# A change to a kernel

A Trainium2 kernel in Tile for eight cores. Each change is traced through the code before it is run; then its result is given, and at the end why.

## The inputs

From the reference program:

~~~python
kernel_name = 'mk_macaron_d1_jaxref_r8_b293f8'
~~~

The reference program's inputs, by name, type and shape, before any split over the cores:

~~~text
L0_attn_x: bfloat16 [2, 2048, 128]
L0_attn_rope_cos: bfloat16 [508, 4]
L0_attn_rope_sin: bfloat16 [508, 4]
L0_attn_wq: bfloat16 [128, 128]
L0_attn_wk: bfloat16 [128, 128]
L0_attn_wv: bfloat16 [128, 128]
L0_attn_wo: bfloat16 [128, 128]
L0_attn_q_norm_w: bfloat16 [8]
L0_attn_k_norm_w: bfloat16 [8]
L0_ffn_gate_w: bfloat16 [8, 128]
L0_ffn_w_gate: bfloat16 [8, 128, 176]
L0_ffn_w_up: bfloat16 [8, 128, 176]
L0_ffn_w_down: bfloat16 [8, 176, 128]
L0_ffn_sw_gate: bfloat16 [128, 176]
L0_ffn_sw_up: bfloat16 [128, 176]
L0_ffn_sw_down: bfloat16 [176, 128]
L0_ffn_shared_gate_w: bfloat16 [1, 128]
~~~

## The kernel

This version passes the check below. Lines that stand in the diff are not repeated here, as marked.

~~~python
import math
import numpy as np
import ml_dtypes
import concourse.tile as tile
import concourse.bass as bass
from concourse import mybir
A = mybir.ActivationFunctionType
O = mybir.AluOpType
AX = mybir.AxisListType
BF = mybir.dt.bfloat16
F16 = mybir.dt.float16
F32 = mybir.dt.float32
I32 = mybir.dt.int32
GROUPS = [list(range(8))]
NCH = 13
SHIFT = 50.0
def input_shard_spec():
    return {}
def _selector():
    s = np.zeros((9, NCH * 128), np.float32)
    for i in range(1584):
        s[i // 176, i] = 1.0
    return s.astype(ml_dtypes.bfloat16)
def _rope_pad():
    t = np.zeros((64, 8), np.float32)
    t[:, 0:4] = 1.0
    return t.astype(ml_dtypes.bfloat16)
class Kern:
    def __init__(self, tc, ins, outs, cp, wp, pp):
# ... lines 30 to 37 stand in the diff
        pid = nc.sync.partition_id()
        for h in range(2):
            xb = cp.tile([128, 2, 128], BF, name=f"xb{h}")
            x = ins["L0_attn_x"]
            nc.sync.dma_start(out=xb[0:64, 0, :], in_=x[h, bass.ds(pid * 64, 64), :])
# ... lines 43 to 50 stand in the diff
        self.id16 = cp.tile([128, 128], F16, name="id16")
        nc.vector.tensor_copy(self.id16[:], self.id32[:])
        self.idb = cp.tile([128, 128], BF, name="idb")
        nc.vector.tensor_copy(self.idb[:], self.id32[:])
        gw = self.gw = cp.tile([9, 128], BF, name="gw")
        nc.scalar.dma_start(out=gw[0:8, :], in_=ins["L0_ffn_gate_w"][:, :])
        nc.scalar.dma_start(out=gw[8:9, :], in_=ins["L0_ffn_shared_gate_w"][:, :])
        self.wg = cp.tile([128, NCH * 128], BF, name="wg")
        self.wu = cp.tile([128, NCH * 128], BF, name="wu")
        for w, a, b in ((self.wg, "L0_ffn_w_gate", "L0_ffn_sw_gate"), (self.wu, "L0_ffn_w_up", "L0_ffn_sw_up")):
# ... lines 61 to 69 stand in the diff
        nc.scalar.dma_start(out=self.wd[0:48, 12, :], in_=ins["L0_ffn_sw_down"][128:176, :])
        wraw = self.wraw = cp.tile([128, 4, 128], BF, name="wraw")
        for i, n in enumerate(("wq", "wk", "wv", "wo")):
            (nc.sync if i % 2 else nc.scalar).dma_start(out=wraw[:, i, :], in_=ins["L0_attn_" + n][:, :])
        nw = cp.tile([128, 2, 8], BF, name="nw")
        for i, n in enumerate(("q_norm_w", "k_norm_w")):
            nc.gpsimd.dma_start(out=nw[:, i, :], in_=ins["L0_attn_" + n][:].unsqueeze(0).broadcast_to([128, 8]))
        dram = self.nc.dram_tensor("rope_tab", [512, 8], BF)
        padt = self.nc.inline_tensor(_rope_pad(), name="rope_pad")
        nc.gpsimd.dma_start(out=dram[0:4, :], in_=padt[0:4, :])
        nc.gpsimd.dma_start(out=dram[4:512, 0:4], in_=ins["L0_attn_rope_cos"][:, :])
        nc.gpsimd.dma_start(out=dram[4:512, 4:8], in_=ins["L0_attn_rope_sin"][:, :])
        pidg = nc.gpsimd.partition_id()
        rb = cp.tile([128, 8], BF, name="rb")
        nc.gpsimd.dma_start(out=rb[0:64, :], in_=padt[:, :])
        nc.gpsimd.dma_start(out=rb[64:128, :], in_=dram[bass.ds(pidg * 64, 64), :])
        self.cos = cp.tile([128, 8], F32, name="cos")
        self.sin = cp.tile([128, 8], F32, name="sin")
        c4 = self.cos[:].rearrange("p (d two) -> p d two", two=2)
        s4 = self.sin[:].rearrange("p (d two) -> p d two", two=2)
        for i in range(2):
            nc.gpsimd.tensor_copy(c4[:, :, i], rb[:, 0:4])
        nc.gpsimd.tensor_scalar(s4[:, :, 0], rb[:, 4:8], -1.0, None, op0=O.mult)
        nc.gpsimd.tensor_copy(s4[:, :, 1], rb[:, 4:8])
        self.wqk = cp.tile([128, 2, 16, 8], F32, name="wqk")
        nc.vector.tensor_scalar(self.wqk[:, 0], nw[:, 0:1, :].broadcast_to([128, 16, 8]), 1.0 / math.sqrt(8.0), None, op0=O.mult)
        nc.vector.tensor_copy(self.wqk[:, 1], nw[:, 1:2, :].broadcast_to([128, 16, 8]))
        self.qtok, self.ktok, self.vown, self.kall, self.vall, self.kown = [], [], [], [], [], []
        for h in range(2):
            q = cp.tile([128, 2, 4, 4, 32], F16, name=f"qtok{h}")
            k = cp.tile([128, 2, 2, 4, 32], F16, name=f"ktok{h}")
            v = cp.tile([128, 2, 16, 9], F16, name=f"vown{h}")
            nc.gpsimd.memset(q[:], 0.0)
            nc.gpsimd.memset(k[:], 0.0)
            nc.gpsimd.memset(k[:, :, :, :, 16], 1.0)
            nc.gpsimd.memset(v[:, :, :, 8], 1.0)
            self.qtok.append(q)
            self.ktok.append(k)
            self.vown.append(v)
# ... lines 109 to 115 stand in the diff
        pt = self.ps("m", [128, 9], BF, "pt_gw")
        nc.tensor.transpose(pt[:], gw[:], self.idb[0:9, 0:9])
        self.gwT = cp.tile([128, 9], BF, name="gwT")
        nc.vector.tensor_copy(self.gwT[:, 0:8], pt[:, 0:8])
        nc.vector.tensor_scalar(self.gwT[:, 8:9], pt[:, 8:9], 0.5, None, op0=O.mult)
    def prep_weights(self):
        nc, cp, wraw = self.nc, self.cp, self.wraw
        pw = self.ps("m", [128, 4, 128], BF, "pt_w")
        for i in range(4):
# ... lines 125 to 141 stand in the diff
        st = wp.tile([128, 2, 6], F32, name=pre + "_st", tag="ln_st", bufs=2)
        mv = wp.tile([128, 2, 2], F32, name=pre + "_mv", tag="ln_mv", bufs=2)
        for j in range(2):
# ... lines 145 to 153 stand in the diff
                nc.vector.tensor_scalar(hi[:, j, :], x[:, j, :], mv[:, j, 0:1], rs[:, j:j + 1], op0=O.subtract, op1=O.mult)
            return hi, None
        xn = wp.tile([128, 2, 128], F32, name=pre + "_xn", tag="ln_xn", bufs=2)
        for j in range(2):
            nc.vector.tensor_scalar(xn[:, j, :], x[:, j, :], mv[:, j, 0:1], rs[:, j:j + 1], op0=O.subtract, op1=O.mult)
        nc.vector.tensor_copy(hi[:], xn[:])
# ... lines 160 to 311 stand in the diff
        with self.tc.collective(replica_groups=GROUPS, shared_outs=[self.kall[h][:], self.vall[h][:]], sems=2) as cc:
            sk, sv = cc.sems
            n = cc.remote_dma_broadcast_einops(self.kall[h][:].rearrange("p r t k -> p r (t k)"), self.kown[h][:].rearrange("p t k -> p (t k)"), remote_sem=sk, repeat="R p f -> S p R f")
# ... lines 315 to 373 stand in the diff
        qT = self.qt[h, hg]
        S = [self.ps("S", [128, 2, 512], F32, f"S{h}{hg}{r}{sp}") for sp in range(2)]
# ... lines 376 to 461 stand in the diff
~~~

## The check

Each version is built for the chip and then run in the instruction-level simulator with its race detector on. The run must end, and the outputs must be finite and agree with the reference within bounds. A version can fail by a data race, a semaphore race, a deadlock, NaN or inf, wrong values, a read of memory that it has not written, or a refusal by the build. The simulator fills memory that was never written with NaN and refuses most reads of bytes that still belong to an earlier tile. Tile gives a tile its slot at its first write; tiles of one tag take their slots in the order in which the code first writes them, while other ready work may be reordered; a deadlock over slots is found when the kernel is built.

## Change 1, to the kernel above

~~~diff
--- before.py
+++ after.py
@@ -30,8 +30,20 @@
         self.tc, self.nc, self.ins, self.out = tc, tc.nc, ins, outs[0]
         self.cp, self.wp, self.pp = cp, wp, pp
     def ps(self, tag, shape, dt, name):
-        bufs = {"S": 3, "m": 1}[tag]
-        return self.pp.tile(shape, dt, name=name, tag=tag, bufs=bufs)
+        if tag == "S":
+            return self.pp.tile(shape, dt, name=name, tag=tag, bufs=3)
+        self.mi = (self.mi + 1) % 2
+        t, o = self.bank1, 256 * self.mi
+        ap = t[0:shape[0], o:o + 256]
+        if dt != F32:
+            ap = ap.bitcast(dt)
+        n = math.prod(shape[1:])
+        ap = ap[:, 0:n]
+        if len(shape) == 3:
+            ap = ap.rearrange("p (a b) -> p a b", a=shape[1])
+        elif len(shape) == 4:
+            ap = ap.rearrange("p (a b c) -> p a b c", a=shape[1], b=shape[2])
+        return ap
     def consts(self):
         nc, cp, ins = self.nc, self.cp, self.ins
         self.x0 = []
@@ -43,8 +55,12 @@
             nc.sync.dma_start(out=xb[64:128, 0, :], in_=x[h, bass.ds(pid * 64 + 1536, 64), :])
             nc.sync.dma_start(out=xb[:, 1, :], in_=x[h, bass.ds(pid * 128 + 512, 128), :])
             self.x0.append(xb)
-        ones = cp.tile([128, 128], F32, name="ones")
+        ones = self.ones = cp.tile([128, 128], F32, name="ones")
         nc.gpsimd.memset(ones[:], 1.0)
+        self.mhalf = cp.tile([128, 64], F32, name="mhalf")
+        nc.gpsimd.memset(self.mhalf[:], -0.5)
+        warm = cp.tile([128, 1], F32, name="warm")
+        nc.scalar.activation(warm[:], ones[:, 0:1], A.Silu)
         self.id32 = cp.tile([128, 128], F32, name="id32")
         nc.gpsimd.affine_select(out=self.id32[:], in_=ones[:], compare_op=O.is_equal, fill=0.0, base=0,
                                 pattern=[[-1, 128]], channel_multiplier=1)
@@ -61,9 +77,10 @@
             eng = nc.scalar if w is self.wg else nc.sync
             eng.dma_start(out=w[:, 0:1408].rearrange("p (e i) -> p e i", e=8), in_=ins[a].rearrange("e h i -> h e i"))
             eng.dma_start(out=w[:, 1408:1584], in_=ins[b][:, :])
-        self.sel = cp.tile([9, NCH * 128], BF, name="sel")
+        self.sel = cp.tile([128, NCH * 128], BF, name="sel")
+        nc.gpsimd.memset(self.sel[:], 0.0)
         selt = self.nc.inline_tensor(_selector(), name="selt")
-        nc.gpsimd.dma_start(out=self.sel[:], in_=selt[:, :])
+        nc.gpsimd.dma_start(out=self.sel[0:9, :], in_=selt[:, :])
         self.wd = cp.tile([128, NCH, 128], BF, name="wd")
         nc.sync.dma_start(out=self.wd[:, 0:11, :], in_=ins["L0_ffn_w_down"].rearrange("e i h -> (e i) h").rearrange("(c p) h -> p c h", p=128))
         nc.scalar.dma_start(out=self.wd[:, 11, :], in_=ins["L0_ffn_sw_down"][0:128, :])
@@ -109,7 +126,15 @@
             self.kown.append(cp.tile([128, 2, 256], F16, name=f"kown{h}"))
             self.kall.append(cp.tile([128, 8, 2, 256], F16, name=f"kall{h}"))
             self.vall.append(cp.tile([128, 8, 2 * 16 * 9], F16, name=f"vall{h}"))
-        self.pv = self.pp.tile([128, 256], F32, name="pv", tag="pv", bufs=1)
+        self.cTs = [cp.tile([128, 256], F16, name=f"cT{i}") for i in range(2)]
+        self.qz = [cp.tile([128, 4, 256], F16, name=f"qz{i}") for i in range(2)]
+        for z in self.cTs + self.qz:
+            nc.gpsimd.memset(z[:], 0.0)
+        self.nc_ = 0
+        self.mi = 0
+        self.bank0 = self.pp.tile([128, 512], F32, name="bank0", tag="bank0", bufs=1)
+        self.bank1 = self.pp.tile([128, 512], F32, name="bank1", tag="bank1", bufs=1)
+        self.pv = self.bank0[:, 0:256]
         nc.vector.memset(self.pv[:], 0.0)
     def prep_gate(self):
         nc, cp, gw = self.nc, self.cp, self.gw
@@ -125,17 +150,11 @@
             nc.tensor.transpose(pw[:, i, :], wraw[:, i, :], self.idb[:])
         self.wqkvo = cp.tile([128, 512], BF, name="wqkvo")
         nc.vector.tensor_copy(self.wqkvo[:], pw[:].rearrange("p a b -> p (a b)"))
-    def rsqrt(self, x, n, pre):
-        nc, wp = self.nc, self.wp
-        sh = wp.tile([128, n], I32, name=pre + "_sh", tag=f"rs_sh{n}", bufs=2)
-        nc.vector.tensor_scalar(sh[:], x.bitcast(I32), 1, None, op0=O.logical_shift_right)
-        y = wp.tile([128, n], F32, name=pre + "_y", tag=f"rs_y{n}", bufs=2)
-        nc.vector.tensor_scalar(y[:].bitcast(I32), sh[:], -1.0, float(0x5F3759DF), op0=O.mult, op1=O.add)
-        t = wp.tile([128, n], F32, name=pre + "_t", tag=f"rs_t{n}", bufs=2)
-        for _ in range(2):
-            nc.vector.tensor_tensor(t[:], y[:], y[:], op=O.mult)
-            nc.vector.scalar_tensor_tensor(t[:], x, -0.5, t[:], op0=O.mult, op1=O.mult)
-            nc.vector.scalar_tensor_tensor(y[:], t[:], 1.5, y[:], op0=O.add, op1=O.mult)
+    def rsqrt(self, x, scale, eps, n, pre):
+        v = self.wp.tile([128, n], F32, name=pre + "_rv", tag=f"rs_v{n}", bufs=2)
+        self.nc.vector.tensor_scalar(v[:], x, scale, eps, op0=O.mult, op1=O.add)
+        y = self.wp.tile([128, n], F32, name=pre + "_rs", tag=f"rs_y{n}", bufs=2)
+        self.nc.gpsimd.tensor_tensor(y[:], v[:], self.mhalf[:, 0:n], op=O.pow)
         return y
     def layernorm(self, x, pre, split):
         nc, wp = self.nc, self.wp
@@ -145,9 +164,7 @@
             nc.vector.bn_stats(st[:, j, :], x[:, j, :])
         for j in range(2):
             nc.vector.bn_aggr(mv[:, j, :], st[:, j, :])
-        ve = wp.tile([128, 2], F32, name=pre + "_ve", tag="ln_ve", bufs=2)
-        nc.vector.tensor_scalar(ve[:], mv[:, :, 1], 1e-5, None, op0=O.add)
-        rs = self.rsqrt(ve[:], 2, pre)
+        rs = self.rsqrt(mv[:, :, 1], 1.0, 1e-5, 2, pre)
         hi = wp.tile([128, 2, 128], F16, name=pre + "_hi", tag="ln_hi", bufs=2)
         if not split:
             for j in range(2):
@@ -160,152 +177,239 @@
         lo = wp.tile([128, 2, 128], F16, name=pre + "_lo", tag="ln_lo", bufs=2)
         nc.vector.tensor_tensor(lo[:], xn[:], hi[:], op=O.subtract)
         return hi, lo
-    def ffn(self, x, h, stage, bg, res):
-        nc, wp = self.nc, self.wp
-        pre = f"f{stage}{h}"
-        hi, lo = self.layernorm(x, pre, True)
-        yield
+    def ln_steps(self, x, pre, split, res):
+        nc, wp = self.nc, self.wp
+        g = nc.gpsimd
+        st = wp.tile([128, 2, 6], F32, name=pre + "_st", tag="ln_st", bufs=2)
+        mv = wp.tile([128, 2, 2], F32, name=pre + "_mv", tag="ln_mv", bufs=2)
+        for j in range(2):
+            nc.vector.bn_stats(st[:, j, :], x[:, j, :])
+        yield 0.5
+        for j in range(2):
+            nc.vector.bn_aggr(mv[:, j, :], st[:, j, :])
+        rs = self.rsqrt(mv[:, :, 1], 1.0, 1e-5, 2, pre)
+        yield 1.0
+        hi = wp.tile([128, 2, 128], F16, name=pre + "_hi", tag="ln_hi", bufs=2)
+        if not split:
+            for j in range(2):
+                nc.vector.tensor_scalar(hi[:, j, :], x[:, j, :], mv[:, j, 0:1], rs[:, j:j + 1], op0=O.subtract, op1=O.mult)
+            res.append((hi, None))
+            yield 0.5
+            return
+        xn = wp.tile([128, 2, 128], F32, name=pre + "_xn", tag="ln_xn", bufs=2)
+        for j in range(2):
+            nc.vector.tensor_scalar(xn[:, j, :], x[:, j, :], mv[:, j, 0:1], rs[:, j:j + 1], op0=O.subtract, op1=O.mult)
+        yield 0.5
+        nc.vector.tensor_copy(hi[:], xn[:])
+        lo = wp.tile([128, 2, 128], F16, name=pre + "_lo", tag="ln_lo", bufs=2)
+        g.tensor_tensor(lo[:], xn[:], hi[:], op=O.subtract)
+        res.append((hi, lo))
+        yield 1.0
+    def gating(self, lg, pre, bg):
+        nc, wp = self.nc, self.wp
+        e = nc.gpsimd if bg else nc.vector
+        t8 = wp.tile([128, 2, 8], F32, name=pre + "_t8", tag="f_t8", bufs=2)
+        for j in range(2):
+            nc.vector.max(t8[:, j, :], lg[:, j, 0:8])
+        yield 0.4
+        nb = wp.tile([128, 2], F32, name=pre + "_nb", tag="f_nb", bufs=2)
+        e.tensor_tensor(nb[:], t8[:, :, 0], t8[:, :, 1], op=O.add)
+        e.tensor_scalar(nb[:], nb[:], -0.5, None, op0=O.mult)
+        e.memset(t8[:, :, 2:8], 3.0e38)
+        yield 0.7 * bg
+        rp = wp.tile([128, 2, 8], F32, name=pre + "_rp", tag="f_rp", bufs=2)
+        for j in range(2):
+            nc.vector.match_replace(rp[:, j, :], t8[:, j, :], lg[:, j, 0:8], -3.0e38)
+        mk = wp.tile([128, 2, 9], F32, name=pre + "_mk", tag="f_mk", bufs=2)
+        nc.gpsimd.memset(mk[:], 1.0)
+        nc.vector.tensor_tensor(mk[:, :, 0:8], rp[:], lg[:, :, 0:8], op=O.not_equal)
+        th = wp.tile([128, 2, 9], F32, name=pre + "_th", tag="f_th", bufs=2)
+        for j in range(2):
+            nc.scalar.activation(th[:, j, 0:8], lg[:, j, 0:8], A.Tanh, bias=nb[:, j:j + 1], scale=1.0)
+        nc.scalar.activation(th[:, :, 8], lg[:, :, 8], A.Tanh)
+        yield 2.0 * bg
+        yield 2.0 * bg
+        c = wp.tile([128, 2, 9], F16, name=pre + "_c", tag="f_c", bufs=2)
+        nc.vector.scalar_tensor_tensor(c[:], th[:], 1.0, mk[:], op0=O.add, op1=O.mult)
+        yield 0.5
+        pc = self.ps("m", [9, 256], F16, pre + "_pc")
+        for j in range(2):
+            nc.tensor.transpose(pc[:, j * 128:(j + 1) * 128], c[:, j, :], self.id16[:])
+        self.cT = self.cTs[self.nc_ % 2]
+        self.nc_ += 1
+        nc.vector.tensor_copy(self.cT[0:9, :], pc[:])
+        yield 0.5
+    def ffn(self, x, y, pre, bg):
+        nc, wp = self.nc, self.wp
+        if bg:
+            res = []
+            yield from self.ln_steps(x, pre, True, res)
+            hi, lo = res[0]
+        else:
+            hi, lo = self.layernorm(x, pre, True)
         pt = self.ps("m", [128, 4, 128], F16, pre + "_pt")
         for j in range(2):
             nc.tensor.transpose(pt[:, j, :], hi[:, j, :], self.id16[:])
+        xT = wp.tile([128, 4, 128], F16, name=pre + "_xT", tag="f_xT", bufs=2)
+        if not bg:
+            nc.vector.tensor_copy(xT[:, 0:2], pt[:, 0:2])
         for j in range(2):
             nc.tensor.transpose(pt[:, 2 + j, :], lo[:, j, :], self.id16[:])
-        xT = wp.tile([128, 4, 128], F16, name=pre + "_xT", tag="f_xT", bufs=2)
-        nc.vector.tensor_copy(xT[:], pt[:])
+        nc.vector.tensor_copy(xT[:, (0 if bg else 2):4], pt[:, (0 if bg else 2):4])
         xhT = xT[:, 0:2, :].rearrange("p a b -> p (a b)")
-        yield
+        yield 0.4
         pl = self.ps("m", [128, 2, 16], F32, pre + "_pl")
         for j in range(2):
             nc.tensor.matmul(pl[:, j, 0:9], xT[:, j, :], self.gwT[:], start=True, stop=False)
             nc.tensor.matmul(pl[:, j, 0:9], xT[:, 2 + j, :], self.gwT[:], start=False, stop=True)
-        yield
         lg = wp.tile([128, 2, 9], F32, name=pre + "_lg", tag="f_lg", bufs=2)
         nc.vector.tensor_copy(lg[:], pl[:, :, 0:9])
-        t8 = wp.tile([128, 2, 8], F32, name=pre + "_t8", tag="f_t8", bufs=2)
-        for j in range(2):
-            nc.vector.max(t8[:, j, :], lg[:, j, 0:8])
-        nb = wp.tile([128, 2], F32, name=pre + "_nb", tag="f_nb", bufs=2)
-        nc.vector.tensor_tensor(nb[:], t8[:, :, 0], t8[:, :, 1], op=O.add)
-        nc.vector.tensor_scalar(nb[:], nb[:], -0.5, None, op0=O.mult)
-        nc.vector.memset(t8[:, :, 2:8], 3.0e38)
-        rp = wp.tile([128, 2, 8], F32, name=pre + "_rp", tag="f_rp", bufs=2)
-        for j in range(2):
-            nc.vector.match_replace(rp[:, j, :], t8[:, j, :], lg[:, j, 0:8], -3.0e38)
-        mk = wp.tile([128, 2, 9], F32, name=pre + "_mk", tag="f_mk", bufs=2)
-        nc.vector.memset(mk[:], 1.0)
-        nc.vector.tensor_tensor(mk[:, :, 0:8], rp[:], lg[:, :, 0:8], op=O.not_equal)
-        th = wp.tile([128, 2, 9], F32, name=pre + "_th", tag="f_th", bufs=2)
-        for j in range(2):
-            nc.scalar.activation(th[:, j, 0:8], lg[:, j, 0:8], A.Tanh, bias=nb[:, j:j + 1], scale=1.0)
-        nc.scalar.activation(th[:, :, 8], lg[:, :, 8], A.Tanh)
-        c = wp.tile([128, 2, 9], F16, name=pre + "_c", tag="f_c", bufs=2)
-        nc.vector.scalar_tensor_tensor(c[:], th[:], 1.0, mk[:], op0=O.add, op1=O.mult)
-        yield
-        yield
-        yield
-        pc = self.ps("m", [9, 256], F16, pre + "_pc")
-        for j in range(2):
-            nc.tensor.transpose(pc[:, j * 128:(j + 1) * 128], c[:, j, :], self.id16[:])
-        cT = wp.tile([9, 256], F16, name=pre + "_cT", tag="f_cT", bufs=2)
-        nc.vector.tensor_copy(cT[:], pc[:])
+        yield 0.3
+        yield from self.gating(lg, pre, bg)
+        cT = self.cT
         hh = wp.tile([128, NCH, 256], F16, name=pre + "_h", tag="f_h", bufs=2)
-        for cp0 in range(0, NCH, 2):
-            n = min(2, NCH - cp0)
-            rows = 128 if n == 2 else 48
-            yield
-            if not bg:
-                gu = self.ps("S", [128, 2, 512], F32, f"{pre}_gu{cp0}")
-                G, U = gu[:, 0, :], gu[:, 1, :]
-            else:
-                G = self.ps("m", [128, 512], F32, f"{pre}_g{cp0}")[:]
-            for i in range(n):
-                cc = cp0 + i
-                nc.tensor.matmul(G[0:rows, i * 256:(i + 1) * 256], self.wg[:, cc * 128:cc * 128 + rows], xhT, start=True, stop=True)
-            sg = wp.tile([128, 512], F16, name=f"{pre}_sg{cp0}", tag="f_sg", bufs=3)
-            nc.scalar.activation(sg[0:rows, 0:n * 256], G[0:rows, 0:n * 256], A.Silu)
-            yield
-            CB = self.ps("m", [128, 512], F32, f"{pre}_cb{cp0}")
-            for i in range(n):
-                cc = cp0 + i
-                nc.tensor.matmul(CB[0:rows, i * 256:(i + 1) * 256], self.sel[:, cc * 128:cc * 128 + rows], cT[:], start=True, stop=True)
-            sc = wp.tile([128, 512], F16, name=f"{pre}_sc{cp0}", tag="f_sc", bufs=3)
-            if bg:
-                nc.vector.tensor_tensor(sc[0:rows, 0:n * 256], CB[0:rows, 0:n * 256], sg[0:rows, 0:n * 256], op=O.mult)
-            else:
-                cs = wp.tile([128, 512], F16, name=f"{pre}_cs{cp0}", tag="f_cs", bufs=3)
-                nc.scalar.copy(cs[0:rows, 0:n * 256], CB[0:rows, 0:n * 256])
-                nc.vector.tensor_tensor(sc[0:rows, 0:n * 256], cs[0:rows, 0:n * 256], sg[0:rows, 0:n * 256], op=O.mult)
-            if bg:
-                yield
-                U = self.ps("m", [128, 512], F32, f"{pre}_u{cp0}")[:]
-            for i in range(n):
-                cc = cp0 + i
-                nc.tensor.matmul(U[0:rows, i * 256:(i + 1) * 256], self.wu[:, cc * 128:cc * 128 + rows], xhT, start=True, stop=True)
-            nc.vector.tensor_tensor(hh[0:rows, cp0:cp0 + n, :].rearrange("p a b -> p (a b)"), U[0:rows, 0:n * 256], sc[0:rows, 0:n * 256], op=O.mult)
-        yield
+        if bg:
+            for cc in range(NCH):
+                rows = 128 if cc < 12 else 48
+                ws = slice(cc * 128, cc * 128 + rows)
+                G = self.ps("m", [128, 256], F32, f"{pre}_g{cc}")
+                nc.tensor.matmul(G[0:rows, :], self.wg[:, ws], xhT, start=True, stop=True)
+                th = wp.tile([128, 256], F16, name=f"{pre}_th{cc}", tag="f_thb", bufs=3)
+                nc.scalar.activation(th[0:rows, :], G[0:rows, :], A.Tanh, scale=0.5)
+                CB = self.ps("m", [128, 256], F32, f"{pre}_cb{cc}")
+                nc.tensor.matmul(CB[0:rows, :], self.sel[:, ws], cT[:], start=True, stop=True)
+                yield 0.4
+                sg = wp.tile([128, 256], F16, name=f"{pre}_sg{cc}", tag="f_sgb", bufs=3)
+                nc.vector.scalar_tensor_tensor(sg[0:rows, :], th[0:rows, :], 1.0, G[0:rows, :], op0=O.add, op1=O.mult)
+                U = self.ps("m", [128, 256], F32, f"{pre}_u{cc}")
+                nc.tensor.matmul(U[0:rows, :], self.wu[:, ws], xhT, start=True, stop=True)
+                yield 0.4
+                sc = wp.tile([128, 256], F16, name=f"{pre}_sc{cc}", tag="f_scb", bufs=3)
+                nc.vector.tensor_tensor(sc[0:rows, :], CB[0:rows, :], sg[0:rows, :], op=O.mult)
+                nc.vector.tensor_tensor(hh[0:rows, cc, :], U[0:rows, :], sc[0:rows, :], op=O.mult)
+                yield 0.7
+        else:
+            for c0 in range(0, NCH, 4):
+                m = min(4, NCH - c0)
+                cs = wp.tile([128, 4, 256], F16, name=f"{pre}_cs{c0}", tag="f_cs", bufs=2)
+                for p0 in range(c0, c0 + m, 2):
+                    n = min(2, NCH - p0)
+                    rows = 128 if n == 2 else 48
+                    gu = self.ps("S", [128, 2, 512], F32, f"{pre}_gu{p0}")
+                    for a, w in ((0, self.wg), (1, self.wu)):
+                        for i in range(n):
+                            cc = p0 + i
+                            nc.tensor.matmul(gu[0:rows, a, i * 256:(i + 1) * 256], w[:, cc * 128:cc * 128 + rows], xhT, start=True, stop=True)
+                    sg = wp.tile([128, 512], F16, name=f"{pre}_sg{p0}", tag="f_sg", bufs=4)
+                    nc.scalar.activation(sg[0:rows, 0:n * 256], gu[0:rows, 0, 0:n * 256], A.Silu)
+                    hv = hh[0:rows, p0:p0 + n, :].rearrange("p a b -> p (a b)")
+                    nc.vector.tensor_tensor(hv, gu[0:rows, 1, 0:n * 256], sg[0:rows, 0:n * 256], op=O.mult)
+                    yield 0
+                rows = 128 if m == 4 else 48
+                CB = self.ps("S", [128, 2, 512], F32, f"{pre}_cb{c0}")
+                cv = CB[:].rearrange("p a b -> p (a b)")
+                for i in range(m):
+                    cc = c0 + i
+                    nc.tensor.matmul(cv[0:rows, i * 256:(i + 1) * 256], self.sel[:, cc * 128:cc * 128 + rows], cT[:], start=True, stop=True)
+                nc.scalar.copy(cs[0:rows, 0:m].rearrange("p a b -> p (a b)"), cv[0:rows, 0:m * 256])
+                hv = hh[0:rows, c0:c0 + m, :].rearrange("p a b -> p (a b)")
+                nc.vector.tensor_tensor(hv, hv, cs[0:rows, 0:m].rearrange("p a b -> p (a b)"), op=O.mult)
+                yield 0
         po = self.ps("m", [128, 2, 128], F32, pre + "_po")
+        k = 0.125 if bg else 0.25
         for j in range(2):
             for cc in range(NCH):
-                if cc == 7 or (j and not cc):
-                    yield
                 rows = 128 if cc < 12 else 48
                 nc.tensor.matmul(po[:, j, :], hh[0:rows, cc, j * 128:(j + 1) * 128], self.wd[0:rows, cc, :], start=(cc == 0), stop=(cc == NCH - 1))
-        y = self.cp.tile([128, 2, 128], F32 if stage == 1 else BF, name=pre + "_y")
-        nc.vector.scalar_tensor_tensor(y[:], po[:], 0.25, x[:], op0=O.mult, op1=O.add)
-        res.append(y)
-    def qkv(self, x, h):
+                if cc in (4, 9) or (cc == NCH - 1 and not j):
+                    yield 0.5 * bg
+        nc.vector.scalar_tensor_tensor(y, po[:], k, x[:], op0=O.mult, op1=O.add)
+        yield 0.4
+    def qkv(self, x, h, bg):
         nc, wp = self.nc, self.wp
         pre = f"a{h}"
-        hi, _ = self.layernorm(x, pre, False)
+        e = nc.gpsimd if bg else nc.vector
+        if bg:
+            res = []
+            yield from self.ln_steps(x, pre, False, res)
+            hi = res[0][0]
+        else:
+            hi, _ = self.layernorm(x, pre, False)
         pt = self.ps("m", [128, 2, 128], F16, pre + "_pt")
         for j in range(2):
             nc.tensor.transpose(pt[:, j, :], hi[:, j, :], self.id16[:])
         xT = wp.tile([128, 2, 128], F16, name=pre + "_xT", tag="a_xT", bufs=2)
         nc.vector.tensor_copy(xT[:], pt[:])
-        ps = self.ps("S", [128, 2, 512], F32, pre + "_qkv")
-        for j in range(2):
-            nc.tensor.matmul(ps[:, j, 0:384], xT[:, j, :], self.wqkvo[:, 0:384], start=True, stop=True)
-        nc.scalar.copy(self.vown[h][:, :, :, 0:8], ps[:, :, 256:384].rearrange("p j (h d) -> p j h d", d=8))
-        sq = wp.tile([128, 2, 256], F32, name=pre + "_sq", tag="a_sq", bufs=2)
-        nc.scalar.activation(sq[:], ps[:, :, 0:256], A.Square)
+        yield 0.4
+        sq = wp.tile([128, 2, 256], F32, name=pre + "_sq", tag="a_sq", bufs=1)
+        if bg:
+            raw = wp.tile([128, 2, 256], F32, name=pre + "_raw", tag="a_raw", bufs=1)
+            for j in range(2):
+                pj = self.ps("m", [128, 256], F32, f"{pre}_qk{j}")
+                nc.tensor.matmul(pj[:], xT[:, j, :], self.wqkvo[:, 0:256], start=True, stop=True)
+                nc.vector.tensor_copy(raw[:, j], pj[:])
+                yield 0.4
+            nc.gpsimd.tensor_tensor(sq[:], raw[:], raw[:], op=O.mult)
+            pv = self.ps("m", [128, 2, 128], F32, f"{pre}_v")
+            for j in range(2):
+                nc.tensor.matmul(pv[:, j], xT[:, j, :], self.wqkvo[:, 256:384], start=True, stop=True)
+            nc.vector.tensor_copy(self.vown[h][:, :, :, 0:8], pv[:].rearrange("p j (h d) -> p j h d", d=8))
+            yield 1.5
+            yield 1.5
+            src = raw
+        else:
+            ps = self.ps("S", [128, 2, 512], F32, pre + "_qkv")
+            for j in range(2):
+                nc.tensor.matmul(ps[:, j, 0:384], xT[:, j, :], self.wqkvo[:, 0:384], start=True, stop=True)
+            nc.scalar.activation(sq[:], ps[:, :, 0:256], A.Square)
+            nc.scalar.copy(self.vown[h][:, :, :, 0:8], ps[:, :, 256:384].rearrange("p j (h d) -> p j h d", d=8))
+            src = ps
         ss = wp.tile([128, 2, 32], F32, name=pre + "_ss", tag="a_ss", bufs=2)
         nc.vector.tensor_reduce(ss[:], sq[:].rearrange("p j (h d) -> p j h d", d=8), axis=AX.X, op=O.add)
-        nc.vector.tensor_scalar(ss[:], ss[:], 0.125, 1e-6, op0=O.mult, op1=O.add)
-        rs = self.rsqrt(ss[:].rearrange("p j h -> p (j h)"), 64, pre)
-        qn = wp.tile([128, 2, 32, 8], F32, name=pre + "_qn", tag="a_qn", bufs=2)
-        for j in range(2):
-            nc.vector.tensor_tensor(qn[:, j], ps[:, j, 0:256].rearrange("p (h d) -> p h d", d=8),
-                                    rs[:, j * 32:(j + 1) * 32].unsqueeze(2).broadcast_to([128, 32, 8]), op=O.mult)
-        w = self.wqk[:].rearrange("p a h d -> p (a h d)").unsqueeze(1).broadcast_to([128, 2, 256])
-        qf = qn[:].rearrange("p j h d -> p j (h d)")
-        nc.vector.tensor_tensor(qf, qf, w, op=O.mult)
-        t1 = wp.tile([128, 32, 8], F32, name=pre + "_t1", tag="a_t1", bufs=2)
-        t2 = wp.tile([128, 32, 8], F32, name=pre + "_t2", tag="a_t2", bufs=2)
-        nc.vector.tensor_tensor(t1[:], qn[:, 0], self.cos[:].unsqueeze(1).broadcast_to([128, 32, 8]), op=O.mult)
+        rs = self.rsqrt(ss[:].rearrange("p j h -> p (j h)"), 0.125, 1e-6, 64, pre)
+        yield 1.0
+        qn = wp.tile([128, 2, 32, 8], F32, name=pre + "_qn", tag="a_qn", bufs=1)
+        for j in range(2):
+            e.tensor_tensor(qn[:, j], src[:, j, 0:256].rearrange("p (h d) -> p h d", d=8),
+                            rs[:, j * 32:(j + 1) * 32].unsqueeze(2).broadcast_to([128, 32, 8]), op=O.mult)
+        w = self.wqk[:].rearrange("p a h d -> p (a h d)")
+        for j in range(2):
+            qf = qn[:, j].rearrange("p h d -> p (h d)")
+            e.tensor_tensor(qf, qf, w, op=O.mult)
+        t1 = wp.tile([128, 32, 8], F32, name=pre + "_t1", tag="a_t1", bufs=1)
+        t2 = wp.tile([128, 32, 8], F32, name=pre + "_t2", tag="a_t2", bufs=1)
+        e.tensor_tensor(t1[:], qn[:, 0], self.cos[:].unsqueeze(1).broadcast_to([128, 32, 8]), op=O.mult)
         for i in range(2):
-            nc.vector.tensor_tensor(t2[:, :, i::2], qn[:, 0, :, 1 - i::2], self.sin[:, i::2].unsqueeze(1).broadcast_to([128, 32, 4]), op=O.mult)
+            e.tensor_tensor(t2[:, :, i::2], qn[:, 0, :, 1 - i::2], self.sin[:, i::2].unsqueeze(1).broadcast_to([128, 32, 4]), op=O.mult)
         v5 = "p (a t g s) d -> p a t g (s d)"
         t1k, t2k = t1[:].rearrange(v5, a=2, t=2, g=4), t2[:].rearrange(v5, a=2, t=2, g=4)
         qk1 = qn[:, 1].rearrange(v5, a=2, t=2, g=4)
         nc.gpsimd.tensor_copy(self.ktok[h][:, 1, :, :, 0:16], qk1[:, 1])
-        nc.vector.tensor_tensor(self.ktok[h][:, 0, :, :, 0:16], t1k[:, 1], t2k[:, 1], op=O.add)
-        for hg in range(4):
-            t, s = divmod(hg, 2)
-            sl = slice(8 * s, 8 * s + 8)
-            nc.gpsimd.tensor_copy(self.qtok[h][:, 1, hg, :, sl], qk1[:, 0, t, :, sl])
-            nc.vector.tensor_tensor(self.qtok[h][:, 0, hg, :, sl], t1k[:, 0, t, :, sl], t2k[:, 0, t, :, sl], op=O.add)
+        e.tensor_tensor(self.ktok[h][:, 0, :, :, 0:16], t1k[:, 1], t2k[:, 1], op=O.add)
+        if bg:
+            for _ in range(8):
+                yield 1.6
         pk = self.ps("m", [128, 2, 256], F16, pre + "_pk")
         for t in range(2):
             for j in range(2):
                 nc.tensor.transpose(pk[:, t, j * 128:(j + 1) * 128], self.ktok[h][:, j, t].rearrange("p g c -> p (g c)"), self.id16[:])
         nc.vector.tensor_copy(self.kown[h][:], pk[:])
-    def qT(self, h, hgs, pre):
+        yield 0.4
+        self.exchange(h)
+        for hg in range(4):
+            t, s = divmod(hg, 2)
+            sl = slice(8 * s, 8 * s + 8)
+            nc.gpsimd.tensor_copy(self.qtok[h][:, 1, hg, :, sl], qk1[:, 0, t, :, sl])
+            e.tensor_tensor(self.qtok[h][:, 0, hg, :, sl], t1k[:, 0, t, :, sl], t2k[:, 0, t, :, sl], op=O.add)
+        if bg:
+            for _ in range(3):
+                yield 1.6
+    def qT(self, h, hg, name, pool, tag):
         nc = self.nc
-        pq = self.ps("m", [128, len(hgs), 256], F16, f"{pre}_pq")
-        for i, hg in enumerate(hgs):
-            for j in range(2):
-                nc.tensor.transpose(pq[:, i, j * 128:(j + 1) * 128], self.qtok[h][:, j, hg].rearrange("p g c -> p (g c)"), self.id16[:])
-        t = self.wp.tile([128, len(hgs), 256], F16, name=f"{pre}_qT", tag=f"qT{len(hgs)}", bufs=2 if len(hgs) > 1 else 8)
+        pq = self.ps("m", [128, 256], F16, f"{name}_pq")
+        for j in range(2):
+            nc.tensor.transpose(pq[:, j * 128:(j + 1) * 128], self.qtok[h][:, j, hg].rearrange("p g c -> p (g c)"), self.id16[:])
+        t = pool.tile([128, 256], F16, name=name, tag=tag, bufs=4)
         nc.vector.tensor_copy(t[:], pq[:])
         return t
     def exchange(self, h):
@@ -315,59 +419,62 @@
             m = cc.remote_dma_broadcast_einops(self.vall[h][:], self.vown[h][:].rearrange("p j h d -> p (j h d)"), remote_sem=sv, repeat="R p f -> S p R f")
             cc.wait_inc(sk, n, acquire=[self.kall[h][:]])
             cc.wait_inc(sv, m, acquire=[self.vall[h][:]])
-    def max_start(self, h):
-        wp, nc = self.wp, self.nc
-        self.mx[h] = mx = self.cp.tile([128, 2, 4, 4], F32, name=f"mx{h}")
-        self.q0[h] = q0 = self.qT(h, range(4), f"q0{h}")
-        yield
-        for g in range(4):
-            pm = self.ps("m", [128, 4, 2, 64], F32, f"pn{h}{g}")
-            for hg in range(4):
-                nc.tensor.matmul(pm[:, hg], q0[32 * g:32 * g + 32, hg, 128:256],
-                                 self.kall[h][32 * g:32 * g + 32, 0:2, hg // 2, 64:128], start=True, stop=True, tile_position=(32 * g, 0))
-            nc.vector.tensor_reduce(mx[:, 1, :, g], pm[:].rearrange("p a b c -> p a (b c)"), axis=AX.X, op=O.max)
-            yield
     def max_hg(self, h, hg):
         nc = self.nc
-        mx, q0 = self.mx[h], self.q0[h]
+        t = hg // 2
+        mx = self.wp.tile([128, 3, 4], F32, name=f"mx{h}{hg}", tag="mx", bufs=3)
+        q0 = self.qT(h, hg, f"q0{h}{hg}", self.wp, "q0")
+        qz = self.qz[self.nz % 2]
+        self.nz += 1
         for g in range(4):
-            pm = self.ps("m", [128, 8, 64], F32, f"pm{h}{hg}{g}")
-            nc.tensor.matmul(pm[:], q0[32 * g:32 * g + 32, hg, 0:128],
-                             self.kall[h][32 * g:32 * g + 32, :, hg // 2, 64:128], start=True, stop=True, tile_position=(32 * g, 0))
-            nc.vector.reduce_max(mx[:, 0, hg, g:g + 1], pm[:].rearrange("p a b -> p (a b)"), axis=AX.X)
-            yield
-        nc.vector.tensor_scalar(self.qtok[h][:, :, hg, :, 16], mx[:, :, hg, :], -1.0, -SHIFT, op0=O.mult, op1=O.add)
-        yield
-        self.qt[h, hg] = self.qT(h, [hg], f"q{h}{hg}")
-        yield
+            sl = slice(32 * g, 32 * g + 32)
+            nc.gpsimd.tensor_copy(qz[sl, g, :], q0[sl, :])
+        yield 0.25
+        if h or hg:
+            yield 0.1
+        for g in range(4):
+            for p in range(2):
+                pm = self.ps("m", [128, 4, 64], F32, f"pm{h}{hg}{g}{p}")
+                nc.tensor.matmul(pm[:], qz[:, g, 0:128], self.kall[h][:, 4 * p:4 * p + 4, t, 64:128], start=True, stop=True)
+                nc.vector.reduce_max(mx[:, p, g:g + 1], pm[:].rearrange("p a b -> p (a b)"), axis=AX.X)
+                yield 0.35
+        for p in range(2):
+            pm = self.ps("m", [128, 2, 2, 64], F32, f"pn{h}{hg}{p}")
+            for i in range(2):
+                nc.tensor.matmul(pm[:, i], qz[:, 2 * p + i, 128:256], self.kall[h][:, 0:2, t, 64:128], start=True, stop=True)
+            nc.vector.tensor_reduce(mx[:, 2, 2 * p:2 * p + 2], pm[:].rearrange("p a b c -> p a (b c)"), axis=AX.X, op=O.max)
+            yield 0.35
+        nc.vector.tensor_tensor(mx[:, 1, :], mx[:, 0, :], mx[:, 1, :], op=O.max)
+        nc.vector.tensor_scalar(self.qtok[h][:, :, hg, :, 16], mx[:, 1:3, :], -1.0, -SHIFT, op0=O.mult, op1=O.add)
+        yield 0.4
+        self.qt[h, hg] = self.qT(h, hg, f"qT{h}{hg}", self.wp, "qT")
+        yield 0.35
     def finish_hg(self, h, hg):
         nc, wp = self.nc, self.wp
         t, s = divmod(hg, 2)
         ot = wp.tile([128, 256], F32, name=f"ot{h}{hg}", tag="t_ot", bufs=2)
         nc.vector.tensor_copy(ot[:], self.pv[:])
-        yield
+        yield 0.35
         pot = self.ps("m", [128, 2, 4, 32], F32, f"pot{h}{hg}")
         for j in range(2):
             nc.tensor.transpose(pot[:, j].rearrange("p g c -> p (g c)"), ot[:, j * 128:(j + 1) * 128], self.id32[:])
-        rl = wp.tile([128, 2, 4], F32, name=f"rl{h}{hg}", tag="t_rl", bufs=2)
-        nc.vector.reciprocal(rl[:], pot[:, :, :, 8])
-        nc.vector.tensor_tensor(self.at[h][:, :, t, :, s, :], pot[:, :, :, 0:8], rl[:].unsqueeze(3).broadcast_to([128, 2, 4, 8]), op=O.mult)
-        yield
-    def project(self, x1, h, res):
+        rl = self.rl[:, h, hg]
+        nc.vector.reciprocal(rl, pot[:, :, :, 8])
+        nc.vector.tensor_tensor(self.at[h][:, :, t, :, s, :], pot[:, :, :, 0:8], rl.unsqueeze(3).broadcast_to([128, 2, 4, 8]), op=O.mult)
+        yield 0.5
+    def project(self, h):
         nc, wp = self.nc, self.wp
         pa = self.ps("m", [128, 2, 128], F16, f"pa{h}")
         for j in range(2):
             nc.tensor.transpose(pa[:, j, :], self.at[h][:, j].rearrange("p t g s d -> p (t g s d)"), self.id16[:])
         aT = wp.tile([128, 2, 128], F16, name=f"aT{h}", tag="t_aT", bufs=2)
         nc.vector.tensor_copy(aT[:], pa[:])
-        yield
+        yield 0.4
         pw = self.ps("m", [128, 2, 128], F32, f"pw{h}")
         for j in range(2):
             nc.tensor.matmul(pw[:, j, :], aT[:, j, :], self.wqkvo[:, 384:512], start=True, stop=True)
-        x2 = self.cp.tile([128, 2, 128], F32, name=f"x2{h}")
-        nc.vector.tensor_tensor(x2[:], pw[:], x1[:], op=O.add)
-        res.append(x2)
-        yield
+        nc.vector.tensor_tensor(self.x2[h][:], pw[:], self.x1[h][:], op=O.add)
+        yield 0.4
     def scores(self, h, hg, r):
         nc = self.nc
         t = hg // 2
@@ -376,86 +483,150 @@
         for j in range(2):
             for g in range(4):
                 nc.tensor.matmul(S[g // 2][:, g % 2, j * 256:(j + 1) * 256], self.kall[h][32 * g:32 * g + 32, r, t, j * 128:(j + 1) * 128],
-                                 qT[32 * g:32 * g + 32, 0, :], start=True, stop=True, tile_position=(32 * g, 0))
+                                 qT[32 * g:32 * g + 32, :], start=True, stop=True, tile_position=(32 * g, 0))
         return S
-    def attention(self, h, bg, S):
-        nc, wp = self.nc, self.wp
-        seq = [(hg, r) for hg in range(4) for r in range(8)]
-        for i, (hg, r) in enumerate(seq):
-            t, s = divmod(hg, 2)
-            P = []
-            for sp in range(2):
-                p = wp.tile([128, 2, 512], BF, name=f"P{h}{hg}{r}{sp}", tag="P", bufs=6)
-                nc.scalar.activation(p[:], S[sp][:], A.Exp)
-                P.append(p)
+    def exps(self, h, hg, r, S):
+        P = []
+        for sp in range(2):
+            p = self.wp.tile([128, 2, 512], BF, name=f"P{h}{hg}{r}{sp}", tag="P", bufs=6)
+            self.nc.scalar.activation(p[:], S[sp][:], A.Exp)
+            P.append(p)
+        return P
+    def values(self, h, hg, r, P):
+        t, s = divmod(hg, 2)
+        v = self.vall[h][:, r, :].rearrange("p (j h d) -> p j h d", j=2, d=9)
+        for j in range(2):
+            for g in range(4):
+                self.nc.tensor.matmul(self.pv[32 * g:32 * g + 9, :], v[:, j, 8 * t + 2 * g + s, :], P[g // 2][:, g % 2, j * 256:(j + 1) * 256],
+                                      start=(r == 0 and j == 0), stop=(r == 7 and j == 1), tile_position=(0, 32 * g))
+    def attention(self, work, start):
+        seq = [(h, hg, r) for h in range(2) for hg in range(4) for r in range(8)]
+        S = self.scores(*seq[0])
+        prev, mxg, bg = None, None, None
+        spent = 0.0
+        for i, (h, hg, r) in enumerate(seq):
+            if hg == 0 and r == 0:
+                for _ in bg or ():
+                    pass
+                bg = work[h]
+                spent = 0.0
+            if r == 0:
+                mxg = self.max_hg(h, hg + 1) if hg < 3 else iter(())
+            P = self.exps(h, hg, r, S)
             if i + 1 < len(seq):
-                while (h, seq[i + 1][0]) not in self.qt:
-                    next(bg)
-                S = self.scores(h, *seq[i + 1])
-            elif h == 0:
-                while (1, 0) not in self.qt:
-                    next(bg)
-                S = self.scores(1, 0, 0)
-            next(bg, None)
-            v = self.vall[h][:, r, :].rearrange("p (j h d) -> p j h d", j=2, d=9)
-            for j in range(2):
-                for g in range(4):
-                    nc.tensor.matmul(self.pv[32 * g:32 * g + 9, :], v[:, j, 8 * t + 2 * g + s, :], P[g // 2][:, g % 2, j * 256:(j + 1) * 256],
-                                     start=(r == 0 and j == 0), stop=(r == 7 and j == 1), tile_position=(0, 32 * g))
-            if r == 7:
-                fin = self.finish_hg(h, hg)
-                next(fin)
-                bg = self.chain(fin, bg)
-            else:
-                next(bg, None)
+                n = seq[i + 1]
+                if (n[0], n[1]) not in self.qt:
+                    for _ in mxg:
+                        pass
+                if (n[0], n[1]) not in self.qt:
+                    for _ in bg:
+                        pass
+                S = self.scores(*n)
+            for _ in range(2):
+                spent += next(mxg, 0.0)
+            if prev is not None:
+                self.values(*prev)
+                if prev[2] == 7:
+                    bg = self.chain(self.finish_hg(prev[0], prev[1]), bg)
+                    spent += next(bg)
+            prev = (h, hg, r, P)
+            target = 1.75 * (i % 32 + 1)
+            while spent < target:
+                c = next(bg, None)
+                if c is None:
+                    break
+                spent += c
+            spent = max(spent, target - 2.0)
         for _ in bg:
             pass
-        return S
+        self.values(*prev)
+        for _ in self.finish_hg(1, 3):
+            pass
+    def attention_exact(self, h):
+        nc, wp = self.nc, self.wp
+        for hg in range(4):
+            nc.vector.memset(self.qtok[h][:, :, hg, :, 16], 0.0)
+            q0 = self.qT(h, hg, f"qX{h}{hg}", wp, "q0")
+            em = wp.tile([128, 2, 2, 4], F32, name=f"em{h}{hg}", tag="em", bufs=2)
+            for g in range(4):
+                for j in range(2):
+                    for p in range(2):
+                        pm = self.ps("S", [128, 2, 512], F32, f"em{h}{hg}{g}{j}{p}")
+                        for i in range(2):
+                            r0 = 4 * p + 2 * i
+                            nc.tensor.matmul(pm[:, i, :], q0[32 * g:32 * g + 32, 128 * j:128 * j + 128],
+                                             self.kall[h][32 * g:32 * g + 32, r0:r0 + 2, hg // 2, :], start=True, stop=True, tile_position=(32 * g, 0))
+                        nc.vector.reduce_max(em[:, p, j, g:g + 1], pm[:].rearrange("p a b -> p (a b)"), axis=AX.X)
+            nc.vector.tensor_tensor(em[:, 0], em[:, 0], em[:, 1], op=O.max)
+            nc.vector.tensor_scalar(self.qtok[h][:, :, hg, :, 16], em[:, 0], -1.0, None, op0=O.mult)
+            self.qt[h, hg] = self.qT(h, hg, f"qE{h}{hg}", self.wp, "qT")
+            for r in range(8):
+                self.values(h, hg, r, self.exps(h, hg, r, self.scores(h, hg, r)))
+            for _ in self.finish_hg(h, hg):
+                pass
+    def check(self):
+        nc, cp = self.nc, self.cp
+        rl = self.rl[:].rearrange("p a b c d -> p (a b c d)")
+        ok = cp.tile([128, 64], F32, name="ok")
+        nc.vector.tensor_scalar(ok[:], rl, 1.0e-36, None, op0=O.is_ge)
+        nc.vector.scalar_tensor_tensor(ok[:], rl, 1.0e25, ok[:], op0=O.is_le, op1=O.mult)
+        cnt = cp.tile([128, 1], F32, name="okc")
+        nc.vector.reduce_sum(cnt[:], ok[:], axis=AX.X)
+        pc = self.ps("m", [1, 1], F32, "okp")
+        nc.tensor.matmul(pc[:], cnt[:], self.ones[:, 0:1], start=True, stop=True)
+        bad = cp.tile([1, 1], I32, name="bad")
+        nc.vector.tensor_scalar(bad[:], pc[:], -1.0, 8192.0, op0=O.mult, op1=O.add)
+        return nc.values_load(bad[0:1, 0:1], min_val=0, max_val=8192)
     def chain(self, *gens):
         for g in gens:
             yield from g
-    def output(self, y, h):
+    def output(self):
         nc = self.nc
-        ya = self.cp.tile([128, 8, 256], BF, name=f"yall{h}")
+        ya = self.cp.tile([128, 8, 512], BF, name="yall")
         with self.tc.collective(replica_groups=GROUPS, shared_outs=[ya[:]], sems=1) as cc:
             (s,) = cc.sems
-            n = cc.remote_dma_broadcast_einops(ya[:], y[:].rearrange("p j c -> p (j c)"), remote_sem=s, repeat="R p f -> S p R f")
+            n = cc.remote_dma_broadcast_einops(ya[:], self.y[:].rearrange("p h j c -> p (h j c)"), remote_sem=s, repeat="R p f -> S p R f")
             cc.wait_inc(s, n, acquire=[ya[:]])
-        o = self.out[h]
-        yv = ya[:].rearrange("p r (j c) -> p r j c", j=2)
-        nc.sync.dma_start(out=o[512:1536].rearrange("(r p) c -> p r c", p=128), in_=yv[:, :, 1, :])
-        nc.scalar.dma_start(out=o[0:512].rearrange("(r p) c -> p r c", p=64), in_=yv[0:64, :, 0, :])
-        nc.sync.dma_start(out=o[1536:2048].rearrange("(r p) c -> p r c", p=64), in_=yv[64:128, :, 0, :])
+        yv = ya[:].rearrange("p r (h j c) -> p r h j c", h=2, j=2)
+        for h in range(2):
+            o = self.out[h]
+            (nc.sync, nc.scalar)[h].dma_start(out=o[512:1536].rearrange("(r p) c -> p r c", p=128), in_=yv[:, :, h, 1, :])
+            (nc.scalar, nc.sync)[h].dma_start(out=o[0:512].rearrange("(r p) c -> p r c", p=64), in_=yv[0:64, :, h, 0, :])
+            nc.gpsimd.dma_start(out=o[1536:2048].rearrange("(r p) c -> p r c", p=64), in_=yv[64:128, :, h, 0, :])
+def run(g):
+    for _ in g:
+        pass
 def kernel(tc, ins, outs):
     with tc.sbuf_pool(name="cp", bufs=1) as cp, tc.sbuf_pool(name="wp", bufs=2) as wp, tc.psum_pool(name="pp", bufs=1) as pp:
         k = Kern(tc, ins, outs, cp, wp, pp)
-        k.mx, k.q0, k.qt = {}, {}, {}
+        k.qt, k.nz = {}, 0
         k.at = [cp.tile([128, 2, 2, 4, 2, 8], F16, name=f"at{h}") for h in range(2)]
+        k.x1 = [cp.tile([128, 2, 128], F32, name=f"x1{h}") for h in range(2)]
+        k.x2 = [cp.tile([128, 2, 128], F32, name=f"x2{h}") for h in range(2)]
+        k.y = cp.tile([128, 2, 2, 128], BF, name="yb")
+        k.rl = cp.tile([128, 2, 4, 2, 4], F32, name="rl")
         k.consts()
         k.prep_gate()
-        x1 = []
-        for h in range(2):
-            for _ in k.ffn(k.x0[h], h, 1, False, x1):
-                pass
-            if h == 0:
-                k.prep_weights()
-            k.qkv(x1[h], h)
-            k.exchange(h)
+        run(k.ffn(k.x0[0], k.x1[0][:], "f10", False))
+        k.prep_weights()
+        run(k.qkv(k.x1[0], 0, False))
         E = mybir.EngineType
-        x2, y = [], []
-        def run(g):
-            for _ in g:
-                pass
-        def out0():
-            yield from k.project(x1[0], 0, x2)
-            yield from k.ffn(x2[0], 0, 2, True, y)
+        def bg0():
+            yield from k.ffn(k.x0[1], k.x1[1][:], "f11", True)
+            yield from k.qkv(k.x1[1], 1, True)
+            yield from k.max_hg(1, 0)
+        def bg1():
+            yield from k.project(0)
+            yield from k.ffn(k.x2[0], k.y[:, 0], "f20", True)
         with tc.manual_schedule(engines={E.PE, E.Activation, E.DVE}):
-            run(k.max_start(0))
             run(k.max_hg(0, 0))
-            S = k.scores(0, 0, 0)
-            S = k.attention(0, k.chain(*[k.max_hg(0, g) for g in (1, 2, 3)], k.max_start(1), *[k.max_hg(1, g) for g in range(4)]), S)
-            k.attention(1, out0(), S)
-            run(k.project(x1[1], 1, x2))
-        k.output(y[0], 0)
-        run(k.ffn(x2[1], 1, 2, False, y))
-        k.output(y[1], 1)
+            k.attention([bg0(), bg1()], None)
+            run(k.project(1))
+        bad = k.check()
+        run(k.ffn(k.x2[1], k.y[:, 1], "f21", False))
+        with tc.If(bad != 0):
+            for h in range(2):
+                k.attention_exact(h)
+                run(k.project(h))
+                run(k.ffn(k.x2[h], k.y[:, h], f"g2{h}", False))
+        k.output()
~~~

### Trace

1. Hunks in order.
- `ps`: tag "m" becomes alternating 256-word halves of the single tile `bank1`; "S" keeps 3 slots of two banks.
- `consts`: adds `self.ones`, `mhalf`, `warm`, a 128-row `sel`, `cTs`, `qz`, `bank0`, `bank1`; `pv` becomes half of `bank0`.
- `rsqrt`: becomes a pow on GpSimd.
- `ln_steps`, `gating`: new generators with costs.
- `ffn`, `qkv`: background forms, with the exchange inside `qkv`.
- `qT`, `max_hg`, `finish_hg`: per head group, with the maximum taken on padded `qz`.
- `attention`: a cost-driven interleave of two generators, `mxg` and `bg`.
- `attention_exact`, `check`: a fallback under `tc.If`.
- `output`: one collective instead of two.
- `kernel`: the second half's first ffn and qkv move under attention.

2. PSUM space. S takes 3 × 2 = 6 banks, `bank0` one, `bank1` one: 8 of 8. "m" shapes: `[128, 4, 128]` F16 is 512 two-byte elements, which fills 256 words; `[128, 2, 4, 32]` F32 is 256 words; `[128, 2, 256]` F16 is 512 elements. Every one fits its half. `self.mi = 0` is set in `consts`, ahead of `prep_gate`, the first user.

3. Operands. In background `ffn`, `sg` takes `th` from SBUF and `G` from PSUM; `sc` takes `CB` from PSUM and `sg` from SBUF; the write to `hh` takes `U` and `sc`. Each has one PSUM tensor input, which respects the Trainium skill's PSUM rule for VectorE. In `qkv`, `e` is GpSimd only when `src` is `raw`, an SBUF copy; in `gating` GpSimd touches `t8`, `nb` and `mk`, also SBUF. `rsqrt` feeds GpSimd `v` and `mhalf`, both written SBUF. No GpSimd operand lies in PSUM.

4. Unwritten bytes. `sel` is zeroed before rows 0 to 8 are loaded, and `cTs` are zeroed with only rows 0 to 8 rewritten, so the K = 128 product over them adds zeros. `qz` is zeroed and each group writes only its own 32 rows at `qz[sl, g, :]`, so the full-height product equals the 32-row one. `pv` is zeroed by `nc.vector.memset(self.pv[:], 0.0)`, which covers the rows above 9 in each quadrant that `finish_hg` copies.

5. Does sharing `bank1` lose protection? With the old "m" tag a second tile had to wait for the first tile's release. Now there is one permanent tile and every call returns a view of it. Tile orders accesses in traced order, so no race or bank collision arises from this. Yet nothing stops a later call from taking a half whose contents are still to be read: ordering only makes the overwrite happen before the later read. So any "m" view read after a `yield` must be examined.

6. Views that cross a yield. `max_hg` reduces `pm` and `pn` before yielding; `finish_hg` consumes `pot`, and `project` consumes `pa` and `pw`, in the same step; `qkv` copies `pj`, `pv` and `pk` before yielding. Background `ffn` differs. It writes `G`, then `CB`, then executes `yield 0.4`, and only afterwards reads `G[0:rows, :]` in `sg`. `CB` is read one yield later still. `po` also spans yields at `cc in (4, 9)`.

7. Can another generator take `bank1` at that yield? In `attention`, each trip runs `spent += next(mxg, 0.0)` twice, then `while spent < target` advances `bg`. If the while stops just after the `G`/`CB` step, the next trip runs two `max_hg` steps first. The numbers decide it.

8. Schedule by hand, h = 0, target 1.75 per trip. `max_hg(0, 1)` yields 0.25, 0.1, eight of 0.35, two of 0.35, 0.4, 0.35: 14 steps, seven trips.
- i = 0: 0.35 from mxg; bg 0.5, 1.0 → 1.85 (target 1.75).
- i = 1: 2.55; bg 0.5, 1.0 → 4.05 (target 3.5).
- i = 2: 4.75; bg 0.4, 0.3 → 5.45 (target 5.25).
- i = 3: 6.15; gating 0.4, 0.7 → 7.25 (target 7.0).
- i = 4: 7.95; gating 2.0 → 9.95 (target 8.75).
- i = 5: 10.65 exceeds 10.5, so bg does not move.
- i = 6: 11.4; gating 2.0 → 13.4 (target 12.25). `qt[0, 1]` is set here.
- i = 7: mxg empty; 0.5, 0.5 → 14.4 (target 14.0). `cT` is ready.
- i = 8: new mxg `max_hg(0, 2)`, 0.25 + 0.1 → 14.75; `finish_hg(0, 0)` first step 0.35 → 15.1; in the while, its second step 0.5 → 15.6, still below 15.75; then `ffn` chunk cc = 0 writes `G` and `CB` and yields 0.4 → 16.0. The while stops there.

9. Trip i = 9. `next(mxg)` runs twice: g = 0, p = 0 and g = 0, p = 1. Each calls `ps("m", [128, 4, 64], ...)`, a full 256-word half, and writes it with `start=True`. `mi` flips twice, so the first lands on the half of `G` and the second on the half of `CB`. Spent is 16.7, target 17.5, so `bg` resumes with
`nc.vector.scalar_tensor_tensor(sg[0:rows, :], th[0:rows, :], 1.0, G[0:rows, :], op0=O.add, op1=O.mult)`.
`G` now holds attention scores, not `x @ wg`. The Tanh in `th` was issued before the yield and used the true `G`, so `sg` is (1 + tanh) times a score. `sc` then multiplies by `CB`, which also holds scores instead of gate weights.

10. Does it recur? A chunk costs 0.4 + 0.4 + 0.7 = 1.5, while a trip leaves bg about 1.05 when mxg is active, so the while stops inside chunks repeatedly; cc = 0 alone already spoils 128 of the 1584 hidden rows for all 256 tokens. `po` is exposed to the same thing: by the PSUM rule a `start=True` matmul clears the written bits of the whole bank on its quadrants, so on a chip even a use of the other half at the yields at `cc in (4, 9)` would make the next `po` matmul overwrite its sum. Whether `po` meets an active mxg need not be settled.

11. Does anything later undo it? The result goes to `k.x1[1]`, which feeds q, k, v of the second half and the residual in `project(1)`. `check` tests only `rl`, the softmax reciprocals; the `tc.If` branch re-runs attention, project and the second ffn, never `f11`. The spoiled `x1[1]` stays. The same structure repeats in `f20` under h = 1.

12. Other kinds. The replaced bytes are written, and belong to the same tile, so no stale-tile refusal follows. Scores are products of normalised q and k, so they stay finite in F16. Slots: P keeps at most four of six live, and `values(*prev)` frees them; S slots are freed by the exps issued before the next scores. The exchange in `qkv` comes before the `max_hg(1, 0)` that reads `kall[1]`. No cycle shows in the printed lines.

13. Weighing. The certain fault on every schedule, since PE, ACT and DVE order is fixed by the traced interleave, is the clobbering of `G` and `CB` across `yield 0.4`. It is ordered, finite and silent, so the forecast is wrong values. The residual doubt is whether the ffn term is large enough against the bounds.

Verdict before the run: it gives wrong values (chance of passing: 6 in 100).

### Result

The version produced NaN or inf.

~~~text
concourse.bass_interp.WorkerFailure: Worker process crashed during simulation: 1 (exit code 1), 2 (exit code 1), 3 (exit code 1), 4 (exit code 1), 5 (exit code 1), 6 (exit code 1), 7 (exit code 1), 8 (exit code 1)
Worker 1 raised bass_rust.NonfiniteError: f11_sc5_1058 has 5 nonfinite elements, 0.0152587890625%
(The other workers' errors are in this exception's `raised`, and on stderr.)
~~~

## Trying a fix

Steps 6 to 9 found it: `f11_sc5` is the `sc` of chunk 5, made after `yield 0.4` from overwritten `G` and `CB`; products of scores can pass the F16 range in 5 of 128 × 256 = 32768 elements (0.01526%). Step 10's `po` has the same slip; no `bank1` view may cross a yield.

~~~diff
--- before.py
+++ after.py
@@ -279,14 +279,12 @@
                 CB = self.ps("m", [128, 256], F32, f"{pre}_cb{cc}")
                 nc.tensor.matmul(CB[0:rows, :], self.sel[:, ws], cT[:], start=True, stop=True)
-                yield 0.4
                 sg = wp.tile([128, 256], F16, name=f"{pre}_sg{cc}", tag="f_sgb", bufs=3)
                 nc.vector.scalar_tensor_tensor(sg[0:rows, :], th[0:rows, :], 1.0, G[0:rows, :], op0=O.add, op1=O.mult)
                 U = self.ps("m", [128, 256], F32, f"{pre}_u{cc}")
                 nc.tensor.matmul(U[0:rows, :], self.wu[:, ws], xhT, start=True, stop=True)
-                yield 0.4
                 sc = wp.tile([128, 256], F16, name=f"{pre}_sc{cc}", tag="f_scb", bufs=3)
                 nc.vector.tensor_tensor(sc[0:rows, :], CB[0:rows, :], sg[0:rows, :], op=O.mult)
                 nc.vector.tensor_tensor(hh[0:rows, cc, :], U[0:rows, :], sc[0:rows, :], op=O.mult)
-                yield 0.7
+                yield 1.5
         else:
             for c0 in range(0, NCH, 4):
@@ -322,8 +320,6 @@
                 rows = 128 if cc < 12 else 48
                 nc.tensor.matmul(po[:, j, :], hh[0:rows, cc, j * 128:(j + 1) * 128], self.wd[0:rows, cc, :], start=(cc == 0), stop=(cc == NCH - 1))
-                if cc in (4, 9) or (cc == NCH - 1 and not j):
-                    yield 0.5 * bg
         nc.vector.scalar_tensor_tensor(y, po[:], k, x[:], op0=O.mult, op1=O.add)
-        yield 0.4
+        yield 0.4 + 2.5 * bg
     def qkv(self, x, h, bg):
         nc, wp = self.nc, self.wp
~~~

Within a chunk, `U` reuses the half of `G` only after `sg` has read it, and `CB` keeps the other half until `sc`. `po` is finished and read before any switch, so neither `max_hg` nor `finish_hg` can intervene. Costs stay 1.5 per chunk and 2.9 for the tail. No tile or bank is added. The coarser interleave changes the traced order slightly; the main risk is a fault later in the run that the NaN hid. Chance of passing: 85 in 100.

The patched version passed the check.

The run confirms that closing the views before a switch suffices; the patched version was not run on a chip. It cures the fault and gives up the interleaving inside a chunk and inside `po`. The `po` hunk was not tested alone. The try's "overwritten `G` and `CB`; products of scores" is false for chunk 5: its `sg` read the true `G`, and what lay over `CB` was F16 q values. Its "no `bank1` view may cross a yield" is stricter than the rule: in change 1 the foreground `ffn` also yields while `po` is open, but `run` drives it alone, so nothing takes `bank1` there.

## Why change 1 failed

All "m" views share `bank1`, and `ps` only flips `self.mi`. Continuing the trace's count: at i = 15 (target 28) `mxg` is spent, and `bg` finishes cc = 4, then stops inside cc = 5 after writing `U`, at 28.15. `sg` is already correct; `U` holds one half and `CB` the other.

At i = 16 a new `max_hg(0, 3)` calls `qT`, whose `pq`, 256 F16 values in 128 words, lands on `CB`'s half. The second step of `finish_hg` puts `pot` on `U`. Resumed, `sc` reads pairs of F16 q values as F32 in columns 0 to 127 of `CB`; the other columns still hold gate weights. An F16 value near 7 in the upper half reads as about 32768, so times an `sg` above 2 it overflows F16. Which values did so is not run.

Views of one permanent tile carry no release. The earlier kernel took separate pooled tiles and read `G`, `CB` and `U` before each yield.

The overwrite is in program order, so a chip would read the same wrong bytes and is harmed too.

The trace in hindsight. Steps 5 to 9 found the real mechanism, and their counts hold. Step 12 went wrong: "Scores are products of normalised q and k, so they stay finite in F16." It assumed that every intruder is an F32 score, and it did not bound the product that `sc` stores. The count stopped at i = 9, short of the trip where `pq = self.ps("m", [128, 256], F16, f"{name}_pq")` takes the half of `CB`. Both `ap.bitcast(dt)` and `qT` were printed.

Step 9's finding that `CB` holds scores is right for cc = 0, and by the same count for cc = 1 and 2, but not for cc = 5. Step 6 leaves out `U`, which is also read one yield after it is written. Step 13 therefore had no ground for "finite and silent". Step 10's `po` exposure is the same slip; the patched version removes the yields between its first matmul and its read. Whether `po` was hit is not run.

To carry over. When pooled PSUM tiles become rotating views of one tile, run the interleave through every generator step that can fall between a view's write and its last read, and note each intruder's dtype: a narrow view read back as F32 may overflow instead of being merely wrong.
